# A change to a kernel

A Trainium2 kernel in raw Bass. Each change is traced through the code before it is run; then its result is given, and at the end why.

## The inputs

From the reference program:

~~~python
kernel_name = 'mk_vit_tower_postln_d2_tok_img1024_r4_68bce4'
~~~

The reference program's inputs, by name, type and shape:

~~~text
x: float32 [16, 3, 96, 96]
L0_tok_W: float32 [768, 256]
L0_tok_b: float32 [256]
L0_attn_Wq: float32 [256, 256]
L0_attn_Wk: float32 [256, 256]
L0_attn_Wv: float32 [256, 256]
L0_attn_Wo: float32 [256, 256]
L0_attn_bo: float32 [256]
L0_attn_rel_emb: float32 [32, 16]
L0_ffn_gate_w: bfloat16 [32, 256]
L0_ffn_bias: float32 [32]
L0_ffn_W1: bfloat16 [32, 256, 128]
L0_ffn_W3: bfloat16 [32, 256, 128]
L0_ffn_W2: bfloat16 [32, 128, 256]
L0_ffn_sw1: bfloat16 [128, 256]
L0_ffn_sw3: bfloat16 [128, 256]
L0_ffn_sw2: bfloat16 [256, 128]
L1_attn_w_qkv: float32 [768, 256]
L1_attn_w_out: float32 [256, 256]
L1_attn_b_out: float32 [256]
L1_ffn_phi_w: float32 [2048, 256]
L1_ffn_phi_b: float32 [2048]
L1_ffn_expert_w: float32 [64, 256, 256]
L1_ffn_expert_b: float32 [64, 256]
~~~

## The kernel

This version passes the check below. Parts that the changes do not touch are left out, as marked.

~~~python
from contextlib import ExitStack
import concourse.bass as bass
from concourse import mybir
ALU = mybir.AluOpType
ACT = mybir.ActivationFunctionType
AX = mybir.AxisListType
F32 = mybir.dt.float32
F16 = mybir.dt.float16
BF16 = mybir.dt.bfloat16
U32 = mybir.dt.uint32
I32 = mybir.dt.int32
P = 128
NIMG, SEQ = 16, 36
TOK = NIMG * SEQ
D = 256
KD = D // P
TILES = -(-TOK // P)
TPAD = TILES * P
LAST = TOK - (TILES - 1) * P
HEADS, DH = 16, 16
HH = HEADS // KD
GROUP = NIMG // 2
GT = GROUP * SEQ
SLOT = 64
PAIRS = NIMG // 2
PATCH_K = 768 // P
NEXP, TOPK, CAP = 32, 4, 256
CHUNKS = [(0, 256), (256, TOK - 256)]
SE, SP = 64, 32
NP_ = SE * SP
NPT = NP_ // P
HALF = NP_ // 2
PAIRS_OF_SLOTS = NPT // 2
EPS = 1e-5
TURNED = ((0, 2 * P), (2 * P, TPAD))
SCALE = DH ** -0.5
MOE_W = 2 * KD * P + D
MOE_CHUNK = 3
PARTS = 4
MOE_LAG = 4
BIAS_FIRST = 6
PHI_FIRST = 36
UNITS = 2 * (NEXP + 1)
EW_SLOTS = 32
C_SCALE = 1024.0
W_SCALE = 256.0
SPLIT = ((0, 0), (0, 1), (1, 0))
EW_DMA = 2
BUCKETS = 32
CF = {}
CB = {}
_at = 0
for _n, _w in (("ident", P), ("head", HH), ("cmask", SEQ), ("keep", SEQ), ("ones32", 32), ("iota", NEXP),
               ("cos", SEQ), ("sin", SEQ)):
    CF[_n] = (_at, _w)
    _at += _w
CF_W = _at
_at = 0
for _n, _w in (("before", P), ("ones", P), ("bucket", SEQ + SLOT - 1)):
    CB[_n] = (_at, _w)
    _at += _w
CB_W = _at + _at % 2
class Chain:
    def __init__(self, eng, sem):
        self.eng, self.sem, self.n = eng, sem, 0
    def mark(self, ins):
        ins.then_inc(self.sem, 1)
        self.n += 1
        return self.n
    def need(self, n):
        self.eng.wait_ge(self.sem, n)
    def link(self, ins):
        self.need(self.mark(ins))
def build(nc, a, out):
    ctx = ExitStack()
    with ctx:
        def sb(name, shape, dt=F32):
            return ctx.enter_context(nc.sbuf_tensor("sb_" + name, shape, dt))
        def sem(name):
            return ctx.enter_context(nc.semaphore(name))
        bank = [ctx.enter_context(nc.psum_tensor(f"bank{i}", [P, 512], F32)) for i in range(8)]
        cf = sb("cf", [P, CF_W])
        cb = sb("cb", [P, CB_W], BF16)
        c = {n: cf[:, o:o + w] for n, (o, w) in CF.items()}
        cbv = {n: cb[:, o:o + w] for n, (o, w) in CB.items()}
        ident = c["ident"]
        spare = sb("spare", [P, 2])
        tokb = sb("tokb", [P, KD])
        attn_b = sb("attn_b", [P, D])
        route_b = sb("route_b", [P, NEXP])
        relp = sb("relp", [96, HEADS], BF16)
        relf = sb("relf", [BUCKETS, 2, HEADS])
        gate_w = sb("gate_w", [P, KD, NEXP], BF16)
        aw = sb("aw", [P, 6, KD, D])
        phi = sb("phi", [P, KD, NP_])
        h = sb("h", [P, TILES, D])
        hT = sb("hT", [P, KD, TPAD])
        xhi = sb("xhi", [P, KD, TPAD], F16)
        xlo = sb("xlo", [P, KD, TPAD], F16)
        stats = sb("stats", [P, 8, 6])
        mv = sb("mv", [P, 8, 2])
        ln = sb("ln", [P, 5, 8])
        ew = sb("ew", [P, EW_SLOTS, KD, D])
        moe_slots = -(-(NEXP + 1) * MOE_W // (2 * KD * D))
        ew_first = EW_SLOTS - moe_slots
        moe_w = ew[:, ew_first:, :, :].rearrange("p a b c -> p (a b c)").bitcast(BF16)[:, 0:(NEXP + 1) * MOE_W]
        moe_w = moe_w.rearrange("p (e w) -> p e w", w=MOE_W)
        R1 = 24800
        r1 = sb("r1", [P, R1])
        def carve(at, *shape):
            n = 1
            for s in shape:
                n *= s
            v = r1[:, at:at + n]
            assert at + n <= R1, (at, shape)
            if len(shape) > 1:
                names = "abcdef"[:len(shape)]
                v = v.rearrange("p (" + " ".join(names) + ") -> p " + " ".join(names),
                                **{x: s for x, s in zip(names[1:], shape[1:])})
            return v
        patches = carve(0, PATCH_K, TOK)
        tokw = carve(PATCH_K * TOK, PATCH_K, D)
        BD = carve(0, 4, GROUP, HH, SEQ)
        at = 4 * GROUP * HH * SEQ
        Vbd = carve(at, NIMG, HEADS // 2, 32); at += NIMG * HEADS // 2 * 32
        xTi = carve(at, KD, NIMG, SLOT); at += KD * NIMG * SLOT
# ... lines 127 to 133 left out
        PT = carve(at, 2, HEADS // 2, 2, SEQ); at += 2 * HEADS * SEQ
# ... lines 135 to 157 left out
        L = carve(at, TILES, NP_); at += TILES * NP_
        Eb = carve(at, 3, HALF)
        Dp = carve(at + 3 * HALF, 3 * HALF).bitcast(F16).rearrange("p (b j n) -> p b j n", b=3, j=2)
        CT = carve(at, 2 * NPT * P).bitcast(F16).rearrange("p (b j n t) -> p b j n t", b=2, j=2, n=NPT)
        at += 2 * NPT * P
        ebr = [None, carve(at, NPT // 2, D)]; at += NPT // 2 * D
        XTt = carve(at, 2, 2, KD, P); at += 4 * KD * P
        Yt = carve(at, NPT, D); at += NPT * D
# ... lines 166 to 168 left out
        smC = carve(at, TILES, 3, SP); at += 3 * TILES * SP
        Xs = Yt
        AW_SLOTS, PHI_SLOTS, BIAS_SLOTS = 6, NP_ // D, NP_ // (2 * KD * D)
        PARTS_AT = 8
        UPPER_AT = PARTS_AT + PHI_SLOTS
        def slot_floats(e0, e1):
            return ew[:, e0:e1].rearrange("p a b c -> p (a b c)")
# ... lines 176 to 180 left out
        PHI_E = PARTS_AT - BIAS_SLOTS
        UPPER_E = PHI_E + PHI_SLOTS
        AW_E = UPPER_E + EW_SLOTS - UPPER_AT
        PARTS_E = AW_E + AW_SLOTS
        AGAIN = PARTS_E + BIAS_SLOTS + PHI_SLOTS
        def expert_at(e, n=1):
            e %= AGAIN
            for first, place, at in ((PARTS_E + BIAS_SLOTS, ew, PARTS_AT), (PARTS_E, ew, 0), (AW_E, aw, 0),
                                     (UPPER_E, ew, UPPER_AT), (PHI_E, phi_slots, 0), (0, ew, BIAS_SLOTS)):
                if e >= first:
                    return place[:, at + e - first:at + e - first + n]
        def units_below(slot):
            return 2 * -(-(slot - ew_first) * KD * D * 2 // MOE_W)
        gT_dram = nc.dram_tensor("gT_scratch", [NEXP, TOK], F32, kind="Internal").ap()
        S = {}
        def s(name):
            if name not in S:
                S[name] = sem(name)
            return S[name]
# ... lines 200 to 218 left out
        def tiles(t):
            return P if t < TILES - 1 else LAST
        def rows(b, t):
            return bank[b + t // 2][:, (t % 2) * D:(t % 2 + 1) * D]
        def eighth(q):
            return q // 4, slice(q % 4 * 512, (q % 4 + 1) * 512)
        def piece(g, dh):
            return dh * 2 + g
# ... lines 227 to 259 left out
            def load_experts(e0, e1):
                for e in range(e0, e1, EW_DMA):
                    i = e // EW_DMA
                    if i >= len(ld_ew):
                        sp.wait_ge(ld_ew[i % len(ld_ew)], 16)
                    sp.dma_start(expert_at(e, EW_DMA).rearrange("p n k h -> p (n k) h"),
                                 ewd[:, e:e + EW_DMA].rearrange("p n k h -> p (n k) h")).then_inc(ld_ew[i % len(ld_ew)], 16)
            def slot_bias(hf):
                for j in range(4):
                    sp.dma_start(ebr[hf][32 * j:32 * j + 32].rearrange("p n d -> p (n d)"),
                                 a["expert_b"][j, hf * NPT // 2 * D:(hf + 1) * NPT // 2 * D]
                                 .partition_broadcast(32)).then_inc(ld_eb[hf], 16)
# ... lines 272 to 298 left out
        def _(pe):
            mm = nc.tensor.matmul
            def proj(b, w, g, dh, src=hT):
                for k in range(KD):
                    m = mm(bank[b][:, 0:GT], aw[:, w, k, dh * P:(dh + 1) * P], src[:, k, g * GT:(g + 1) * GT],
                           start=(k == 0), stop=(k == KD - 1))
                return m
            def values(w, b, signal, first=0):
                for j in range(2):
                    for k in range(KD):
                        m = mm(bank[first + b][:, j * D:(j + 1) * D],
                               xTi[:, k, 4 * b + 2 * j:4 * b + 2 * j + 2, :].rearrange("p i t -> p (i t)"),
                               aw[:, w, k, :], start=(k == 0), stop=(k == KD - 1), skip_group_check=True)
                m.then_inc(s(signal), 1)
            def out_proj(w, signal):
                for t in range(TILES):
                    for k in range(KD):
                        m = mm(rows(0, t), oT[:, k, t * P:(t + 1) * P], aw[:, w, k, :],
                               start=(k == 0), stop=(k == KD - 1), skip_group_check=True)
                    m.then_inc(s(signal), 1)
            def turn(base):
                for t in range(TILES):
                    pe.wait_ge(s("ln_ok"), base + t + 1)
                    for dh in range(KD):
                        to = bank[3 + dh][:, t * P:(t + 1) * P] if t < 2 else bank[5 + dh][:, (t - 2) * P:(t - 1) * P]
                        m = nc.tensor.transpose(to, h[:, t, dh * P:(dh + 1) * P], ident)
                    if t in (1, TILES - 1):
                        m.then_inc(s("lnT_mm"), 1)
# ... lines 327 to 381 left out
            def turn0(i):
                pe.wait_ge(s("p_ok"), i + 1)
                if i == 0:
                    pe.wait_ge(s("v_sb_a"), 4)
                    pe.wait_ge(s("v_sb_d"), 4)
                if i >= 1:
                    pe.wait_ge(s("pt_ok"), i)
                for hp in range(HEADS // 2):
                    m = nc.tensor.transpose(bank[4 + hp // 4][:, (hp % 4) * P:(hp % 4 + 1) * P],
                                            Pb[:, i % 2, hp].rearrange("p a b -> p (a b)"), ident)
                m.then_inc(s("tr_mm"), 1)
            def apply0(i):
                pe.wait_ge(s("pt_ok"), i + 1)
                if i >= 2:
                    pe.wait_ge(s("oT_ok"), i - 1)
                for im in range(2):
                    for hp in range(HEADS // 2):
                        m = mm(bank[6 + i % 2][32 * (hp % 4):32 * (hp % 4) + 32,
                                              (hp // 4) * 2 * SEQ + im * SEQ:(hp // 4) * 2 * SEQ + (im + 1) * SEQ],
                               Vbd[:, 2 * i + im, hp, :], PT[:, i % 2, hp, im, :],
                               start=True, stop=True, skip_group_check=True)
                m.then_inc(s("av_mm"), 1)
# ... lines 404 to 431 left out
            def queue_places():
                pe.wait_ge(s("mask_ok"), 1)
                for t in range(TILES):
                    for j in range(t + 1):
                        m = mm(bank[7][:, t * NEXP:(t + 1) * NEXP], cbv["before" if j == t else "ones"],
                               maskb[:, j, :], start=(j == 0), stop=(j == t), skip_group_check=True)
                m.then_inc(s("pos_mm"), 1)
            def turn_gates():
                pe.wait_ge(s("g_ok"), 1)
                for t in range(TILES):
                    b, o = (7, t * P) if t < 4 else (0, 0)
                    m = nc.tensor.transpose(bank[b][0:NEXP, o:o + P], rsc[:, 5, t, :], ident)
                m.then_inc(s("gT_mm"), 1)
# ... lines 445 to 552 left out
            def gather(u):
                hf, t = u // TILES, u % TILES
                pe.wait_ge(s("dl_ok"), u + 1)
                if u == 0:
                    pe.wait_ge(s("hl_ok"), 1)
                if u == TILES:
                    pe.wait_ge(s("xt_sb"), 4)
                k = tiles(t)
                for n in range(8):
                    for i, j in SPLIT:
                        m = mm(bank[4 + n // 2][:, (n % 2) * D:(n % 2 + 1) * D],
                               Dp[0:k, u % 3, i, n * P:(n + 1) * P], hp[0:k, t, j, :],
                               start=(t == 0 and n % 2 == 0 and i + j == 0), stop=(t == TILES - 1 and i == 1),
                               skip_group_check=True)
                m.then_inc(s("xt_mm"), 1)
            def slots_in(m):
                pe.wait_ge(s("xtan"), 2 * m + 2)
                if m >= 2:
                    pe.wait_ge(s("xtT_sb"), m - 1)
                for i in range(2):
                    for k in range(KD):
                        o = (i * KD + k) * P
                        x = nc.tensor.transpose(bank[m % 2][:, o:o + P], Xs[:, 2 * m + i, k * P:(k + 1) * P], ident)
                x.then_inc(s("xtT_mm"), 1)
            def slots_out(m):
                pe.wait_ge(s("xtT_sb"), m + 1)
                if m >= 2:
                    pe.wait_ge(s("yt_sb"), m - 1)
                for e in range(8 * m, 8 * m + 8, EW_DMA):
                    i = e // EW_DMA
                    pe.wait_ge(ld_ew[i % len(ld_ew)], 16 * (i // len(ld_ew) + 1))
                for i in range(2):
                    for k in range(KD):
                        for j in range(4):
                            x = mm(bank[2 + m % 2][32 * j:32 * j + 32, i * D:(i + 1) * D],
                                   XTt[:, m % 2, i, k, 32 * j:32 * j + 32], expert_at(8 * m + 4 * i + j)[:, 0, k, :],
                                   start=(k == 0), stop=(k == KD - 1), skip_group_check=True)
                x.then_inc(s("yt_mm"), 1)
            def turn_weights(t):
                if t == 0:
                    pe.wait_ge(s("xt_sb"), 8)
                pe.wait_ge(s("nC"), t + 1)
                for b in range(4):
                    if t >= 1:
                        pe.wait_ge(s("ct_lo"), 4 * (t - 1) + b + 1)
                    for q in range(4):
                        n = 4 * b + q
                        m = nc.tensor.transpose(bank[4 + b][:, q * P:(q + 1) * P], L[:, t, n * P:(n + 1) * P], ident)
                    m.then_inc(s("ct_mm"), 1)
            def combine(t):
                pe.wait_ge(s("ct_sb"), 4 * (t + 1))
                pe.wait_ge(s("ct_lo"), 4 * (t + 1))
                if t == 0:
                    pe.wait_ge(s("yh_ok"), 4)
                    pe.wait_ge(s("yl_ok"), 4)
                    pe.wait_ge(s("yt_sb"), PAIRS_OF_SLOTS)
                    pe.wait_ge(s("xtT_sb"), PAIRS_OF_SLOTS)
                if t >= 2:
                    pe.wait_ge(s("y_sb"), t - 1)
                k = tiles(t)
                for n in range(NPT):
                    for i, j in SPLIT:
                        m = mm(bank[t % 2][0:k, 0:D], CT[:, t % 2, i, n, 0:k], Yp[:, n, j, :],
                               start=(n == 0 and i + j == 0), stop=(n == NPT - 1 and i == 1))
                m.then_inc(s("y_mm"), 1)
            for u in range(2 * TILES + 3):
                if u < 2 * TILES - 1:
                    logits(u)
                if u == 2 * TILES - 2:
                    logits(u + 1)
                if u >= 3:
                    gather(u - 3)
            pe.wait_ge(s("l_sb"), 4 * TILES)
            for m in range(PAIRS_OF_SLOTS + 1):
                if m == PAIRS_OF_SLOTS - 1:
                    turn_weights(0)
                if m < PAIRS_OF_SLOTS:
                    slots_in(m)
                if m > 0:
                    slots_out(m - 1)
            for t in range(1, TILES + 1):
                if t < TILES:
                    turn_weights(t)
                combine(t - 1)
        @block.scalar
        def _(act):
            A = nc.scalar.activation
            def scaled_copies(to, src):
                for hd in range(HH):
                    m = A(to[:, :, hd, :], src, ACT.Copy, scale=c["head"][:, hd:hd + 1])
                return m
            def values_evac(b, im, signal, first=0):
                v = bank[first + b][64 * im:64 * im + 64, :].rearrange("p (j h a d) -> p j h a d", j=2, a=2, d=DH)
                for par in range(2):
                    to = Vbd[64 * par:64 * par + 64, 4 * b:4 * b + 4].rearrange("p (j i) h d -> p j i h d", i=2)
                    m = A(to[:, :, im, :, DH * par:DH * par + DH], v[:, :, :, par, :], ACT.Copy)
                m.then_inc(s(signal), 1)
            roots = [0]
            def std(t0, t1):
                roots[0] += 1
                act.wait_ge(s("var_ok"), roots[0])
                A(ln[:, 1, t0:t1], ln[:, 0, t0:t1], ACT.Sqrt).then_inc(s("std_ok"), 1)
            def high_rows(n):
                for i, (c0, c1) in enumerate(TURNED):
                    act.wait_ge(s("lnT_mm"), 2 * n - 1 + i)
                    for dh in range(KD):
                        A(xhi[:, dh, c0:c1], bank[3 + 2 * i + dh][:, 0:c1 - c0], ACT.Copy).then_inc(s("xhi_ok"), 1)
            def warm(f):
                A(spare[:, 1:2], spare[:, 0:1], f)
            act.wait_ge(s("spare_ok"), 1)
            act.wait_ge(s("ld_const"), 96)
            for i in range(4):
                dh, g = i // 2, i % 2
                act.wait_ge(s("hT_mm"), i + 1)
                A(hT[:, dh, g * GT:(g + 1) * GT], bank[i][:, 0:GT], ACT.Identity,
                  bias=tokb[:, dh:dh + 1]).then_inc(s("hT_sb"), 1)
            for i in range(4):
                dh, g = i // 2, i % 2
# ... lines 671 to 673 left out
                A(pads[:, 0, dh, g * GROUP:(g + 1) * GROUP, 0:SEQ],
                  bank[i][:, 0:GT].rearrange("p (i t) -> p i t", i=GROUP), ACT.Copy, scale=SCALE).then_inc(s("q_sb"), 1)
            for g in range(2):
                act.wait_ge(s("k_mm"), 2 * g + 2)
# ... lines 678 to 682 left out
            def evac_pt(i):
                act.wait_ge(s("tr_mm"), i + 1)
                if i >= 2:
                    act.wait_ge(s("av_mm"), i - 1)
                for b in range(2):
                    m = A(PT[:, i % 2, 4 * b:4 * b + 4],
                          bank[4 + b][:, :].rearrange("p (h i q) -> p h i q", h=4, i=2)[:, :, :, 0:SEQ], ACT.Copy)
                m.then_inc(s("pt_ok"), 1)
# ... lines 691 to 703 left out
            def unit(u):
                return u % 2, CHUNKS[u % 2][1]
            def silu(u):
                act.wait_ge(s("ab_mm"), u + 1)
                if u >= 2:
                    act.wait_ge(s("p1_ok"), u - 1)
                A(act_s[:, u % 2, 0:unit(u)[1]], bank[3 + 2 * (u % 2)][:, 0:unit(u)[1]], ACT.Silu)\
                    .then_inc(s("silu_ok"), 1)
            def high(u):
                act.wait_ge(s("m_ok"), u + 1)
                if u >= PARTS:
                    act.wait_ge(s("w2_used"), u - PARTS + 1)
                n = unit(u)[1]
                A(parts[:, u % PARTS, 0, 0:n], act_m[:, u % 3, 0:n], ACT.Copy).then_inc(s("hi_ok"), 1)
            def middle(u):
                act.wait_ge(s("rest_ok"), u + 1)
                n = unit(u)[1]
                A(parts[:, u % PARTS, 1, 0:n], act_r[:, u % 2, 0:n], ACT.Copy).then_inc(s("mid_ok"), 1)
            for u in range(UNITS + 2):
# ... lines 723 to 732 left out
                if u in range(PHI_FIRST, PHI_FIRST + 16, 2):
                    k, o = eighth((u - PHI_FIRST) // 2)
                    if u == PHI_FIRST:
                        act.wait_ge(s("ld_phi"), 32)
                        act.wait_ge(s("w2_used"), units_below(UPPER_AT))
                    A(phip[:, 0, k, o], phi[:, k, o], ACT.Copy, scale=W_SCALE).then_inc(s("phi_hi"), 1)
            std(0, 2)
            std(2, 5)
# ... lines 741 to 744 left out
            def plain1(u):
                src = Qs[:, 1, u, :].rearrange("p (i t) -> p i t", i=GROUP)
                scaled_copies(BD[:, 2 * u + 1], src).then_inc(s("q1a_ok"), 1)
# ... lines 748 to 764 left out
            for st in range(16):
                act.wait_ge(s("s1_mm"), st + 1)
                if st >= 3:
                    act.wait_ge(s("av1_mm"), st - 2)
                for kind in range(2):
                    m = A(E1[:, st % 3, kind].rearrange("p a b c -> p (a b c)"),
                          bank[2 * (st % 2) + kind][:, 0:288], ACT.Exp, scale=SCALE)
                m.then_inc(s("e1_ok"), 1)
            std(0, 2)
            std(2, 5)
            warm(ACT.Exp)
            high_rows(3)
            A(hp[:, :, 0, :], h[:, :, :], ACT.Copy).then_inc(s("hh_ok"), 1)
            def exp_c(t):
                act.wait_ge(s("sC"), t + 1)
                A(L[:, t, :], L[:, t, :], ACT.Exp).then_inc(s("eC"), 1)
            def slots_tanh(n):
                if n % 8 == 0:
                    act.wait_ge(s("xln"), n // 8 + 1)
                i = n % 8
                A(Xs[:, n, :], Xs[:, n, :], ACT.Tanh, bias=ln[:, 4, i:i + 1], scale=ln[:, 2, i:i + 1])\
                    .then_inc(s("xtan"), 1)
            def slots_turned(m):
                act.wait_ge(s("xtT_mm"), m + 1)
                if m >= 2:
                    act.wait_ge(s("yt_mm"), m - 1)
                A(XTt[:, m % 2].rearrange("p i a b -> p (i a b)"), bank[m % 2][:, :], ACT.Copy)\
                    .then_inc(s("xtT_sb"), 1)
            def slots_high(q):
                act.wait_ge(s("yt_sb"), 2 * q + 2)
                n = slice(4 * (q % 2), 4 * (q % 2) + 4)
                A(Yp[:, 4 * q:4 * q + 4, 0, :], ebr[q // 2][:, n, :], ACT.Copy).then_inc(s("yh_ok"), 1)
            def weights_turned(t):
                for b in range(4):
                    act.wait_ge(s("ct_mm"), 4 * t + b + 1)
                    if t >= 2 and b == 0:
                        act.wait_ge(s("y_mm"), t - 1)
                    A(CT[:, t % 2, 0, 4 * b:4 * b + 4].rearrange("p a b -> p (a b)"), bank[4 + b][:, :],
                      ACT.Copy, scale=C_SCALE).then_inc(s("ct_sb"), 1)
            def logits_out(u):
                hf, t = u // TILES, u % TILES
                for q in range(2):
                    o = hf * HALF + q * 512
                    act.wait_ge(s("l_mm"), 2 * u + q + 1)
                    A(L[:, t, o:o + 512], bank[(2 * u + q) % 4][:, :], ACT.Copy, scale=1.0 / W_SCALE)\
                        .then_inc(s("l_sb"), 1)
            def exp_d(u):
                act.wait_ge(s("sD"), u + 1)
                A(Eb[:, u % 3, :], Eb[:, u % 3, :], ACT.Exp).then_inc(s("eD"), 1)
            def high_d(u):
                act.wait_ge(s("nD"), u + 1)
                if u >= 3:
                    act.wait_ge(s("xt_mm"), u - 2)
                A(Dp[:, u % 3, 0, :], Eb[:, u % 3, :], ACT.Copy, scale=C_SCALE).then_inc(s("dh_ok"), 1)
            for u in range(2 * TILES + 2):
                if u < 2 * TILES:
                    logits_out(u)
                if 1 <= u <= 2 * TILES:
                    exp_d(u - 1)
                if u >= 2:
                    high_d(u - 2)
            for m in range(-1, PAIRS_OF_SLOTS):
                if m >= 0:
                    slots_turned(m)
                if m + 1 < PAIRS_OF_SLOTS:
                    slots_tanh(2 * m + 2)
                    slots_tanh(2 * m + 3)
                if m == 0:
                    exp_c(0)
                if m == 3:
                    slots_high(0)
                if m == 4:
                    exp_c(1)
                if m == PAIRS_OF_SLOTS - 2:
                    weights_turned(0)
            slots_high(1)
            slots_high(2)
            exp_c(2)
            slots_high(3)
            for t in range(1, TILES):
                if t + 2 < TILES:
                    exp_c(t + 2)
                weights_turned(t)
            std(0, 4)
            std(4, 5)
        @block.vector
        def _(dve):
            V = nc.vector
            ch = Chain(dve, s("dve_chain"))
            link = ch.link
            def layernorm(signal, counts, groups, k_last):
                for b0, b1 in groups:
                    for b in range(b0, b1):
                        dve.wait_ge(s(signal), counts[b])
                        w, k = (2, P) if b < 2 else (1, k_last)
                        link(V.tensor_tensor(
                            h[0:k, 2 * b:2 * b + w, :], bank[b][0:k, 0:w * D].rearrange("p (t d) -> p t d", t=w),
                            h[0:k, 2 * b:2 * b + w, :], ALU.add))
                        for t in range(2 * b, 2 * b + w):
                            m = V.bn_stats(stats[:, t, :], h[:, t, :])
                    link(m)
                    normed(2 * b0, min(2 * b1, TILES), "ln_ok")
            roots = [0]
            def normed(t0, t1, signal):
                for t in range(t0, t1):
                    m = V.bn_aggr(mv[:, t, :], stats[:, t, :])
                link(m)
                roots[0] += 1
                V.tensor_scalar(ln[:, 0, t0:t1], mv[:, t0:t1, 1], EPS, None, ALU.add).then_inc(s("var_ok"), 1)
                dve.wait_ge(s("std_ok"), roots[0])
                link(V.reciprocal(ln[:, 2, t0:t1], ln[:, 1, t0:t1]))
                newton_step(t0, t1)
                for t in range(t0, t1):
                    V.tensor_scalar(h[:, t, :], h[:, t, :], mv[:, t, 0:1], ln[:, 2, t:t + 1], ALU.subtract,
                                    ALU.mult).then_inc(s(signal), 1)
            def turned(n):
                for i, (c0, c1) in enumerate(TURNED):
                    dve.wait_ge(s("lnT_mm"), 2 * n - 1 + i)
                    V.tensor_copy(hT[:, 1, c0:c1], bank[4 + 2 * i][:, 0:c1 - c0]).then_inc(s("lnT_sb"), 1)
            high_count = [0]
            def low_rows():
                for i, (c0, c1) in enumerate(TURNED):
                    for dh in range(KD):
                        high_count[0] += 1
                        dve.wait_ge(s("xhi_ok"), high_count[0])
                        V.tensor_tensor(xlo[:, dh, c0:c1], bank[3 + 2 * i + dh][:, 0:c1 - c0], xhi[:, dh, c0:c1],
                                        ALU.subtract).then_inc(s("lnT_sb"), 1)
            def newton_step(t0, t1):
                v, y, x = ln[:, 0, t0:t1], ln[:, 2, t0:t1], ln[:, 3, t0:t1]
                link(V.tensor_tensor(x, y, y, ALU.mult))
                link(V.scalar_tensor_tensor(x, x, -0.5, v, ALU.mult, ALU.mult))
                link(V.scalar_tensor_tensor(y, x, 1.5, y, ALU.add, ALU.mult))
            def values_evac(b, im, signal, first=0):
                v = bank[first + b][64 * im:64 * im + 64, :].rearrange("p (j h a d) -> p j h a d", j=2, a=2, d=DH)
                for par in range(2):
                    to = Vbd[64 * par:64 * par + 64, 4 * b:4 * b + 4].rearrange("p (j i) h d -> p j i h d", i=2)
                    m = V.tensor_copy(to[:, :, im, :, DH * par:DH * par + DH], v[:, :, :, par, :])
                m.then_inc(s(signal), 1)
            def expand(to, src):
                return V.tensor_tensor(to, src.unsqueeze(2).broadcast_to([P, GROUP, HH, SEQ]),
                                       c["head"].unsqueeze(1).unsqueeze(3).broadcast_to([P, GROUP, HH, SEQ]),
                                       ALU.mult)
            V.memset(spare[:, :], 1.0).then_inc(s("spare_ok"), 1)
            V.memset(hT[:, :, TOK:TPAD], 0.0).then_inc(s("hT_zero"), 1)
# ... lines 909 to 917 left out
            for hf in range(2):
                k0 = hf * (SEQ // 2)
                m = V.tensor_tensor(
                    bias0[:, :, k0:k0 + SEQ // 2],
                    bank[6 + hf][:, 0:SEQ // 2 * HEADS].rearrange("p (k h) -> p h k", h=HEADS),
                    c["cmask"][:, k0:k0 + SEQ // 2].unsqueeze(1).broadcast_to([P, HEADS, SEQ // 2]), ALU.add)
            m.then_inc(s("bias_ok"), 1)
            for i in range(3):
                dve.wait_ge(s("h_tr"), i + 1)
                w = 2 if i < 2 else 1
                V.tensor_tensor(h[:, 2 * i:2 * i + w, :],
                                bank[4 + i % 2][:, 0:w * D].rearrange("p (t d) -> p t d", t=w),
                                attn_b[:, :].unsqueeze(1).broadcast_to([P, w, D]), ALU.add).then_inc(s("h_res"), 1)
            dve.wait_ge(s("hT_mm"), 4)
            for g in range(2):
# ... lines 933 to 935 left out
            def add0(i):
                dve.wait_ge(s("sc_mm"), i + 1)
                if i >= 3:
                    dve.wait_ge(s("p_ok"), i - 2)
                for dh in range(KD):
                    m = V.tensor_tensor(S0[:, i % 3, 8 * dh:8 * dh + 8, :],
                                        bank[2 * (i % 2) + dh][:, 0:288].rearrange("p (h k) -> p h k", h=8),
                                        bias0[:, 8 * dh:8 * dh + 8, :], ALU.add)
                m.then_inc(s("sc_free"), 1)
                dve.wait_ge(s("sc_free"), i + 1)
                V.tensor_reduce(sm0[:, i % 3, 0, :], S0[:, i % 3], AX.X, ALU.max).then_inc(s("mx_ok"), 1)
            def sum0(i):
                dve.wait_ge(s("exp_ok"), i + 1)
                link(V.tensor_reduce(sm0[:, i % 3, 1, :], S0[:, i % 3], AX.X, ALU.add))
                V.reciprocal(sm0[:, i % 3, 2, :], sm0[:, i % 3, 1, :]).then_inc(s("rs_ok"), 1)
            def out0(i):
                dve.wait_ge(s("av_mm"), i + 1)
                V.tensor_copy(oT[:, :, 2 * i * SEQ:2 * (i + 1) * SEQ],
                              bank[6 + i % 2][:, 0:4 * SEQ].rearrange("p (a b) -> p a b", a=KD)).then_inc(s("oT_ok"), 1)
# ... lines 955 to 989 left out
            link(V.tensor_scalar(rsc[:, 6], bank[7][:, 0:TILES * NEXP].rearrange("p (t e) -> p t e", t=TILES),
                                 float(CAP), None, ALU.is_lt))
            V.tensor_tensor(rsc[:, 5], rsc[:, 4], rsc[:, 6], ALU.mult).then_inc(s("g_ok"), 1)
            def product(u):
                n = CHUNKS[u % 2][1]
                dve.wait_ge(s("silu_ok"), u + 1)
                if u >= 2:
                    dve.wait_ge(s("m_ok"), u - 1)
                V.tensor_tensor(act_p[:, u % 2, 0:n], bank[4 + 2 * (u % 2)][:, 0:n], act_s[:, u % 2, 0:n],
                                ALU.mult).then_inc(s("p1_ok"), 1)
            def rest(u):
                n = CHUNKS[u % 2][1]
                dve.wait_ge(s("hi_ok"), u + 1)
                V.tensor_tensor(act_r[:, u % 2, 0:n], act_m[:, u % 3, 0:n], parts[:, u % PARTS, 0, 0:n],
                                ALU.subtract).then_inc(s("rest_ok"), 1)
            def low_part(u):
                n = CHUNKS[u % 2][1]
                dve.wait_ge(s("mid_ok"), u + 1)
                V.tensor_tensor(parts[:, u % PARTS, 2, 0:n], act_r[:, u % 2, 0:n], parts[:, u % PARTS, 1, 0:n],
                                ALU.subtract).then_inc(s("parts_ok"), 1)
            def split_phi(u):
# ... lines 1011 to 1017 left out
                if 0 <= step < 28:
# ... lines 1019 to 1023 left out
                    if step == 0:
                        link(V.tensor_scalar(b, b, W_SCALE / 32, None, ALU.mult))
                    elif step in (2, 5):
                        link(V.tensor_tensor(b, b, part, ALU.subtract))
# ... lines 1028 to 1042 left out
            def by_image(v):
                return v.rearrange("p (i t) -> p i t", i=GROUP)
            for n in range(8):
# ... lines 1046 to 1053 left out
                swapped, turned_x = by_image(rt[:, n % 2, 0]), by_image(rt[:, n % 2, 1])
                V.tensor_tensor(turned_x, src, c["cos"].unsqueeze(1).broadcast_to([P, GROUP, SEQ]), ALU.mult)
                link(V.stream_shuffle(swapped, src, swap))
                link(V.tensor_tensor(swapped, swapped, c["sin"].unsqueeze(1).broadcast_to([P, GROUP, SEQ]), ALU.mult))
                V.tensor_tensor(to, turned_x, swapped, ALU.add).then_inc(s("rope_ok"), 1)
            dve.wait_ge(s("zero_ok"), 6)
            for j in range(4):
                dve.wait_ge(s("v1_mm"), j + 1)
                values_evac(j, 1, "v1_d", 4)
            def plain1(u):
                dve.wait_ge(s("s1_mm"), 4 * (u - 1))
                expand(BD[:, 2 * (u % 2) + 1], Qs[:, 1, u, :].rearrange("p (i t) -> p i t", i=GROUP))\
                    .then_inc(s("q1d_ok"), 1)
            def out1(st):
                u, j = st // 4, st % 4
                g, dh = u // 2, u % 2
                dve.wait_ge(s("av1_mm"), st + 1)
                link(V.reciprocal(dn1[:, st % 2, :], bank[5 + 2 * (st % 2)][:, 0:2 * SEQ]))
                o = (g * GROUP + 2 * j) * SEQ
                V.tensor_tensor(oT[:, dh, o:o + 2 * SEQ], bank[4 + 2 * (st % 2)][:, 0:2 * SEQ], dn1[:, st % 2, :],
                                ALU.mult).then_inc(s("o1_ok"), 1)
            for st in range(17):
                if st >= 1:
# ... lines 1077 to 1080 left out
            for t in range(TILES):
                m = V.tensor_tensor(h[:, t, :], h[:, t, :], attn_b[:, :], ALU.add)
            link(m)
            layernorm("wo1_mm", (2, 4, 5), ((0, 1), (1, 3)), P)
            low_rows()
            def max_c(t, hf):
                V.tensor_reduce(smC[:, t, 2 * hf, :],
                                L[:, t, hf * HALF:(hf + 1) * HALF].rearrange("p (n s) -> p s n", s=SP), AX.X,
                                ALU.max).then_inc(s("pC"), 1)
                if hf:
                    dve.wait_ge(s("pC"), TILES + t + 1)
                    V.tensor_tensor(smC[:, t, 0, :], smC[:, t, 0, :], smC[:, t, 2, :], ALU.max).then_inc(s("mC"), 1)
            def sum_c(t):
                dve.wait_ge(s("eC"), t + 1)
                link(V.tensor_reduce(smC[:, t, 1, :], L[:, t, :].rearrange("p (n s) -> p s n", s=SP), AX.X,
                                     ALU.add))
                return ch.mark(V.reciprocal(smC[:, t, 1, :], smC[:, t, 1, :]))
            def norm_c(t, summed):
                ch.need(summed)
                V.tensor_tensor(L[:, t, :].rearrange("p (n s) -> p n s", s=SP),
                                L[:, t, :].rearrange("p (n s) -> p n s", s=SP),
                                smC[:, t, 1, :].unsqueeze(1).broadcast_to([P, SE, SP]),
                                ALU.mult).then_inc(s("nC"), 1)
            def max_d(u):
                hf, t = u // TILES, u % TILES
                dve.wait_ge(s("l_sb"), 2 * u + 2)
                V.tensor_reduce(smD[:, u % 2, 0, :],
                                L[:, t, hf * HALF:(hf + 1) * HALF].rearrange("p (n s) -> p n s", s=SP), AX.X,
                                ALU.max).then_inc(s("mD"), 1)
            def sum_d(u):
                dve.wait_ge(s("eD"), u + 1)
                if u >= 2:
                    dve.wait_ge(s("nD"), u - 1)
                link(V.tensor_reduce(smD[:, u % 2, 1, :], Eb[:, u % 3].rearrange("p (n s) -> p n s", s=SP), AX.X,
                                     ALU.add))
                V.reciprocal(smD[:, u % 2, 1, :], smD[:, u % 2, 1, :]).then_inc(s("rD"), 1)
            def low_d(u):
                dve.wait_ge(s("dh_ok"), u + 1)
                V.scalar_tensor_tensor(Dp[:, u % 3, 1, :], Eb[:, u % 3, :], C_SCALE, Dp[:, u % 3, 0, :], ALU.mult,
                                       ALU.subtract).then_inc(s("dl_ok"), 1)
            def slots_clip(hf):
                dve.wait_ge(s("xt_mm"), TILES * (hf + 1))
                for b in range(4):
                    V.tensor_scalar(Xs[:, 8 * hf + 2 * b:8 * hf + 2 * b + 2, :],
                                    bank[4 + b][:, :].rearrange("p (n d) -> p n d", n=2), -33000.0 * C_SCALE, 65000.0 * C_SCALE,
                                    ALU.max, ALU.min).then_inc(s("xt_sb"), 1)
            def slots_stats(n0, n1):
                dve.wait_ge(s("xt_sb"), 4 * (n0 // 8 + 1))
                for n in range(n0, n1):
                    m = V.bn_stats(stats[:, n % 8, :], Xs[:, n, :])
                return ch.mark(m)
            def slots_variance(hf, last):
                ch.need(last)
                for n in range(8):
                    m = V.bn_aggr(mv[:, n, :], stats[:, n, :])
                link(m)
                link(V.tensor_scalar(ln[:, 0, 0:8], mv[:, 0:8, 1], EPS * C_SCALE ** 2, None, ALU.add))
            def slots_norm(hf):
                guess = ln[:, 2, 0:8].bitcast(I32)
                link(V.tensor_scalar(guess, ln[:, 0, 0:8].bitcast(I32), 1, None, ALU.logical_shift_right))
                link(V.tensor_scalar(guess, guess, -1, 0x5F3759DF, ALU.mult, ALU.add))
                for _ in range(3):
                    newton_step(0, 8)
                V.scalar_tensor_tensor(ln[:, 4, 0:8], mv[:, 0:8, 0], -1.0, ln[:, 2, 0:8], ALU.mult, ALU.mult)\
                    .then_inc(s("xln"), 1)
            def slots_out(m):
                hf = m // 4
                dve.wait_ge(s("yt_mm"), m + 1)
                if m % 4 == 0:
                    dve.wait_ge(ld_eb[hf], 64)
                b = ebr[hf][:, 2 * (m % 4):2 * (m % 4) + 2, :].rearrange("p n d -> p (n d)")
                V.tensor_tensor(b, bank[2 + m % 2][:, :], b, ALU.add).then_inc(s("yt_sb"), 1)
            for u in range(2 * TILES + 2):
                if u == TILES + 3:
                    slots_clip(0)
                if u < 2 * TILES:
                    max_d(u)
                if 1 <= u <= 2 * TILES:
                    sum_d(u - 1)
                if u >= 2:
                    low_d(u - 2)
                if u < 2 * TILES:
                    max_c(u % TILES, u // TILES)
                if u == 2 * TILES:
                    last = slots_stats(0, 8)
            slots_variance(0, last)
            slots_norm(0)
            def weights_low(t):
                for b in range(4):
                    dve.wait_ge(s("ct_sb"), 4 * t + b + 1)
                    n = slice(4 * b, 4 * b + 4)
                    V.scalar_tensor_tensor(CT[:, t % 2, 1, n].rearrange("p a b -> p (a b)"), bank[4 + b][:, :],
                                           C_SCALE, CT[:, t % 2, 0, n].rearrange("p a b -> p (a b)"), ALU.mult,
                                           ALU.subtract).then_inc(s("ct_lo"), 1)
            slots_clip(1)
            for m in range(PAIRS_OF_SLOTS // 2):
                slots_out(m)
                if m < 2:
                    last = slots_stats(8 + 4 * m, 12 + 4 * m)
                if m == 1:
                    slots_variance(1, last)
                if m == 2:
                    slots_norm(1)
            summed = sum_c(0)
            slots_out(4)
            norm_c(0, summed)
            slots_out(5)
            summed = sum_c(1)
            slots_out(6)
            weights_low(0)
            slots_out(7)
            norm_c(1, summed)
            norm_c(2, sum_c(2))
            for t in range(TILES):
                k = tiles(t)
                if t + 1 < TILES:
                    weights_low(t + 1)
                if t + 3 < TILES:
                    norm_c(t + 3, sum_c(t + 3))
                dve.wait_ge(s("y_mm"), t + 1)
                V.scalar_tensor_tensor(h[0:k, t, :], bank[t % 2][0:k, 0:D], 1.0 / C_SCALE, h[0:k, t, :], ALU.mult,
                                       ALU.add).then_inc(s("y_sb"), 1)
                dve.wait_ge(s("y_sb"), t + 1)
                m = V.bn_stats(stats[:, t, :], h[:, t, :])
                if t == TILES - 2:
                    link(m)
                    normed(0, t + 1, "fin_ok")
            link(m)
            normed(TILES - 1, TILES, "fin_ok")
        @block.gpsimd
        def _(pool):
            G = nc.gpsimd
# ... lines 1213 to 1222 left out
            def bcast(v):
                return v.unsqueeze(2).broadcast_to([P, HEADS, SEQ])
            def norm0(i):
                pool.wait_ge(s("rs_ok"), i + 1)
                if i >= 2:
                    pool.wait_ge(s("tr_mm"), i - 1)
                G.tensor_tensor(Pb[:, i % 2].rearrange("p a b c -> p (a b) c")[:, :, 0:SEQ], S0[:, i % 3],
                                bcast(sm0[:, i % 3, 2, :]), ALU.mult).then_inc(s("p_ok"), 1)
            for i in range(PAIRS + 1):
                if i < PAIRS:
# ... lines 1233 to 1237 left out
            for u in range(UNITS):
# ... lines 1239 to 1246 left out
                G.tensor_tensor(act_m[:, u % 3, 0:n], act_p[:, u % 2, 0:n], gbc[:, (e - 1) % 3, t0:t0 + n],
                                ALU.mult).then_inc(s("m_ok"), 1)
            pool.wait_ge(s("w2_used"), UNITS)
            G.memset(pads[:, :, :, :, SEQ:SLOT], 0.0).then_inc(s("zero_ok"), 1)
# ... lines 1251 to 1256 left out
            def rotated1(u):
                if u >= 2:
                    pool.wait_ge(s("s1_mm"), 4 * (u - 1))
                pool.wait_ge(s("rope_ok"), (1, 3, 2, 4)[u])
                src = Qs[:, 0, u, :].rearrange("p (i t) -> p i t", i=GROUP)
                G.tensor_tensor(BD[:, 2 * (u % 2)], src.unsqueeze(2).broadcast_to([P, GROUP, HH, SEQ]),
                                c["head"].unsqueeze(1).unsqueeze(3).broadcast_to([P, GROUP, HH, SEQ]),
                                ALU.mult).then_inc(s("q1p_ok"), 1)
            rotated1(0)
            rotated1(1)
            for st in range(16):
                pool.wait_ge(s("e1_ok"), st + 1)
                v = E1[:, st % 3, 0].rearrange("p a b c -> p (a b) c")
                G.tensor_tensor(v, v, c["keep"].unsqueeze(1).broadcast_to([P, 8, SEQ]), ALU.mult)\
                    .then_inc(s("e1m_ok"), 1)
                if st % 4 == 3 and st < 8:
                    rotated1(st // 4 + 2)
            def by_expert(v):
                return v.rearrange("p (n s) -> p n s", s=SP)
            def sub_d(u):
                hf, t = u // TILES, u % TILES
                pool.wait_ge(s("mD"), u + 1)
                if u >= 3:
                    pool.wait_ge(s("dl_ok"), u - 2)
                G.tensor_tensor(by_expert(Eb[:, u % 3]), by_expert(L[:, t, hf * HALF:(hf + 1) * HALF]),
                                smD[:, u % 2, 0, :].unsqueeze(2).broadcast_to([P, HALF // SP, SP]),
                                ALU.subtract).then_inc(s("sD"), 1)
            def norm_d(u):
                pool.wait_ge(s("rD"), u + 1)
                G.tensor_tensor(by_expert(Eb[:, u % 3]), by_expert(Eb[:, u % 3]),
                                smD[:, u % 2, 1, :].unsqueeze(2).broadcast_to([P, HALF // SP, SP]),
                                ALU.mult).then_inc(s("nD"), 1)
            def sub_c(t):
                pool.wait_ge(s("mC"), t + 1)
                pool.wait_ge(s("sD"), TILES + t + 1)
                G.tensor_tensor(by_expert(L[:, t, :]), by_expert(L[:, t, :]),
                                smC[:, t, 0, :].unsqueeze(1).broadcast_to([P, SE, SP]),
                                ALU.subtract).then_inc(s("sC"), 1)
# ... lines 1295 to 1301 left out
            def slots_low(q):
                pool.wait_ge(s("yh_ok"), q + 1)
                n = slice(4 * (q % 2), 4 * (q % 2) + 4)
                G.tensor_tensor(Yp[:, 4 * q:4 * q + 4, 1, :], ebr[q // 2][:, n, :], Yp[:, 4 * q:4 * q + 4, 0, :],
                                ALU.subtract).then_inc(s("yl_ok"), 1)
# ... lines 1307 to 1310 left out
def vit_tower(nc, *args):
    build(nc, dict(zip(NAMES, args[:-1])), args[-1])
NAMES = ["patches", "tok_w", "tok_b", "wq0", "wk0", "wv0", "wo0", "bo0", "rel_emb", "gate_w", "route_b", "moe_w",
# ... lines 1314 to 1317 left out
    def f(n):
        return cf[:, CF[n][0]:CF[n][0] + CF[n][1]]
    def b(n):
        return cb[:, CB[n][0]:CB[n][0] + CB[n][1]]
# ... lines 1322 to 1345 left out
def kernel(**inputs):
# ... lines 1347 to 1353 left out
    def expert(w1, w3, w2):
        n = w1.shape[0]
        up = [w.reshape(n, KD, P, P).transpose(0, 2, 1, 3).reshape(n, P, KD * P) for w in (w1, w3)]
        return _np.concatenate(up + [w2], axis=2)
# ... lines 1358 to 1378 left out
    for name in NAMES:
        v = _np.ascontiguousarray(host[name])
        arrays[f"in_{name}_dram"] = v
        args.append(nc.dram_tensor(f"in_{name}_dram", v.shape, _mybir.dt.from_np(v.dtype), kind="ExternalInput").ap())
    out = nc.dram_tensor("out_0_dram", (TOK, D), _mybir.dt.float32, kind="ExternalOutput").ap()
# ... lines 1384 to 1387 left out
~~~

## The check

Each version is built for the chip and then run in the instruction-level simulator with its race detector on. The run must end, and the outputs must be finite and agree with the reference within bounds. A version can fail by a data race, a semaphore race, a deadlock, NaN or inf, wrong values, a read of memory that it has not written, or a refusal by the build. The simulator fills memory that was never written with NaN and refuses most reads of bytes that still belong to an earlier tile.

## Change 1, to the kernel above

~~~diff
--- before.py
+++ after.py
@@ -38,6 +38,7 @@
 MOE_CHUNK = 3
 PARTS = 4
 MOE_LAG = 4
+TURN_AT = 6
 BIAS_FIRST = 6
 PHI_FIRST = 36
 UNITS = 2 * (NEXP + 1)
@@ -624,7 +625,7 @@
                     gather(u - 3)
             pe.wait_ge(s("l_sb"), 4 * TILES)
             for m in range(PAIRS_OF_SLOTS + 1):
-                if m == PAIRS_OF_SLOTS - 1:
+                if m == TURN_AT:
                     turn_weights(0)
                 if m < PAIRS_OF_SLOTS:
                     slots_in(m)
@@ -829,17 +830,16 @@
                 if m + 1 < PAIRS_OF_SLOTS:
                     slots_tanh(2 * m + 2)
                     slots_tanh(2 * m + 3)
-                if m == 0:
-                    exp_c(0)
-                if m == 3:
+                if m in (0, 3):
+                    exp_c(m // 3)
+                if m == 2:
                     slots_high(0)
                 if m == 4:
-                    exp_c(1)
-                if m == PAIRS_OF_SLOTS - 2:
+                    slots_high(1)
+                if m == TURN_AT - 1:
                     weights_turned(0)
-            slots_high(1)
+            exp_c(2)
             slots_high(2)
-            exp_c(2)
             slots_high(3)
             for t in range(1, TILES):
                 if t + 2 < TILES:
@@ -1159,12 +1159,14 @@
                     sum_d(u - 1)
                 if u >= 2:
                     low_d(u - 2)
-                if u < 2 * TILES:
+                if u < 2 * TILES - 2:
                     max_c(u % TILES, u // TILES)
                 if u == 2 * TILES:
                     last = slots_stats(0, 8)
             slots_variance(0, last)
             slots_norm(0)
+            max_c(TILES - 2, 1)
+            max_c(TILES - 1, 1)
             def weights_low(t):
                 for b in range(4):
                     dve.wait_ge(s("ct_sb"), 4 * t + b + 1)
@@ -1173,23 +1175,16 @@
                                            C_SCALE, CT[:, t % 2, 0, n].rearrange("p a b -> p (a b)"), ALU.mult,
                                            ALU.subtract).then_inc(s("ct_lo"), 1)
             slots_clip(1)
-            for m in range(PAIRS_OF_SLOTS // 2):
+            slots_variance(1, slots_stats(8, 16))
+            slots_norm(1)
+            for m in range(PAIRS_OF_SLOTS):
                 slots_out(m)
-                if m < 2:
-                    last = slots_stats(8 + 4 * m, 12 + 4 * m)
-                if m == 1:
-                    slots_variance(1, last)
-                if m == 2:
-                    slots_norm(1)
-            summed = sum_c(0)
-            slots_out(4)
-            norm_c(0, summed)
-            slots_out(5)
-            summed = sum_c(1)
-            slots_out(6)
-            weights_low(0)
-            slots_out(7)
-            norm_c(1, summed)
+                if m in (0, 3):
+                    summed = sum_c(m // 3)
+                if m in (1, 4):
+                    norm_c(m // 3, summed)
+                if m == TURN_AT - 1:
+                    weights_low(0)
             norm_c(2, sum_c(2))
             for t in range(TILES):
                 k = tiles(t)
~~~

### Trace

1. Hunks in order.
- Constant `TURN_AT = 6`.
- PE: `turn_weights(0)` moves from m = 7 to m = 6 (banks 4-7; `nC`, `xt_sb`, `ct_mm`).
- ACT: `exp_c(0)` at m = 0 and `exp_c(1)` at m = 3; `slots_high(0)` at m = 2; `slots_high(1)` at m = 4; `weights_turned(0)` at m = 5; `exp_c(2)` before `slots_high(2)`.
- DVE: the last two second-half `max_c` calls (t = 3, 4) move after `slots_norm(0)` (`L`, `smC`, `pC`, `mC`).
- DVE: statistics, variance and norm of the second half (`stats`, `mv`, `ln`, `xln`) all move before `slots_out(0)`. `sum_c`, `norm_c` and `weights_low(0)` are placed inside one loop over m = 0..7.

2. PE, `turn_weights(0)` at m = 6. It waits `xt_sb` >= 8, so banks 4-7 have been read by both clips, and `nC` >= 1, which comes from `norm_c(0)` at DVE m = 1. At PE m = 6, `slots_out(4)` has been issued and `slots_out(5)` has not. Does DVE need `yt_mm` 6 before it gives `nC` 1? DVE m = 1 needs only `yt_mm` 2, from PE m = 2. No cycle here.

3. ACT loop.
- m = 0: `slots_turned(0)`, tanh 2 and 3, then `exp_c(0)`, which waits `sC` 1, which waits `mC` 1. `max_c(0,1)` ran in the DVE loop at u = 5.
- m = 2: `slots_high(0)` waits `yt_sb` 2. DVE gives it at its m = 1, after `sum_c(0)`, which needs `eC` 1; ACT gave that at m = 0. PE's `slots_out(1)` needs `xtT_sb` 2, given at ACT m = 1, and `slots_in(2)` before it needs `xtan` 6, from tanh 4 and 5 at ACT m = 1.
- m = 3: `exp_c(1)` waits `sC` 2.
- m = 4: `slots_high(1)` waits `yt_sb` 4, i.e. DVE `slots_out(3)`, which precedes `sum_c(1)`. It needs `yt_mm` 4, whose PE instruction follows `slots_in(4)` (`xtan` 10, tanh 8 and 9 at ACT m = 3). These are earlier on ACT.
- m = 5: `weights_turned(0)` waits `ct_mm` 1..4, from PE m = 6. Before that PE needs `slots_in(5)` (`xtan` 12, tanh 10 and 11 at ACT m = 4) and `slots_out(4)` (`xtT_sb` 5). Both are earlier.

4. DVE m = 5: `slots_out(5)` waits `yt_mm` 6. PE gives it at m = 6 after `turn_weights(0)` and `slots_in(6)`, which waits `xtan` 14. Tanh 12 and 13 stand before `weights_turned(0)` at ACT m = 5, so this is met. `weights_low(0)` then waits `ct_sb` 1..4, given by ACT m = 5. `norm_c(2, sum_c(2))` waits `eC` 3 from `exp_c(2)`, which follows ACT m = 7 and waits for Pool's `sub_c(2)`. Pool's order of `sub_c` against `slots_low` is in the left-out lines 1295-1301 and 1307-1310. No deadlock is shown by the printed lines.

5. Moved `max_c`. Counts: `pC` goes 1..5 for hf = 0, then 6..8 in the loop, then 9 and 10. `max_c(3,1)` waits `pC` >= 5 + 3 + 1 = 9 and `max_c(4,1)` waits 10, each met by its own increment. The order of the `mC` increments stays 1..5. They read `L[:, 3]` and `L[:, 4]`; the last `max_d` waited `l_sb` 20, and the writer that modifies `L[:, 3]` is `sub_c(3)`, behind `mC` 4. The first-half maxima for t = 3, 4 ran at u = 3, 4. Nothing here is unordered.

6. `slots_clip(1)` waits `xt_mm` >= 10. `gather(9)` needs `dl_ok` 10 (`low_d(9)` at u = 11) and, at u = 5 of gather, `xt_sb` 4 from `slots_clip(0)` at DVE u = 8. This place is unchanged apart from the two maxima in front. It writes `Xs` slots 8-15; ACT's tanh is on slots 0-7 at that time, which are other bytes.

7. `slots_stats(8, 16)` waits `xt_sb` >= 8 and writes `stats[:, 0:8]`. The readers of the old contents are the `bn_aggr` of `slots_variance(0)`, on the same engine and followed by `link(m)`, so they have completed. `slots_variance(1)` needs the mark, then rewrites `mv` and `ln[:, 0]`. Does ACT read either of these during tanh? Tanh takes `bias=ln[:, 4, i:i + 1], scale=ln[:, 2, i:i + 1]`, so rows 0 and 3 and `mv` are DVE-only here.

8. `slots_norm(1)` writes `guess = ln[:, 2, 0:8]`, then row 2 three times through `newton_step`, then row 4. ACT's `slots_tanh(0..7)` read exactly `ln[:, 4, i]` and `ln[:, 2, i]` with the first half's values, behind `xln` >= 1. What makes DVE wait until those reads end? In the kernel before the change, `slots_norm(1)` stood after `slots_out(2)`, which waits `yt_mm` >= 3. PE's `slots_out(2)` is issued in m = 3, after `slots_in(3)` with `pe.wait_ge(s("xtan"), 2 * m + 2)` = 8. So tanh 0..7 were complete before row 2 was rewritten.

9. In the new order the DVE waits between the `xln` 1 increment and the first write of row 2 are: `pC` 9 and 10 (its own), `xt_mm` 10, `xt_sb` 8 (its own) and `dve_chain` (its own). `xt_mm` 10 comes from PE's last gather, issued before the loop with `slots_in`; it says nothing of `xtan`. DVE never waits `xtan` itself. No path leads from tanh 0..7 to this write.

10. Run by hand: ACT performs tanh 0 and 1 at m = -1, 2 and 3 at m = 0, 4 and 5 at m = 1, 6 and 7 at m = 2. `slots_turned(2)`, ahead of tanh 6 and 7, needs `yt_mm` >= 1, and `exp_c(0)` of 2048 elements also lies between. DVE meanwhile does two maxima, four clips, eight statistics and the variance, and no wait for ACT, then writes row 2. The engines are independent processors, and the Trainium skill's overview calls unsynced access to the same memory a real hazard. Depending on timing, tanh 4..7 take second-half scale and shift, giving wrong values too.

11. Could the second `xln` increment cure it? `slots_tanh(8)` waits `xln` 2, which orders only DVE to ACT for later reads. The missing direction is ACT's read before DVE's write, and `xln` does not carry it.

12. Remaining places: `ln[:, 2]` is next written by `normed` near the end, behind `y_mm`, long after all tanh. `slots_out(0)` still waits `ld_eb[0]` 64. `norm_c(1, summed)` at m = 4 uses the mark made at m = 3, so the chain is intact. `combine` still waits `yh_ok` 4 and `yl_ok` 4. No new operand form appears, and no space is added.

13. Weighing: the deadlock candidates close on the printed lines. The unordered rewrite of `ln[:, 2, 0:8]` and `ln[:, 4, 0:8]` against the tanh reads is present on every schedule, since no wait separates them. Wrong values would only follow from the same fault. The forecast is that the race detector reports DVE's write in `slots_norm(1)` against ACT's reads in `slots_tanh`.

Verdict before the run: it fails with a data race (chance of passing: 4 in 100).

### Result

The version failed with a data race.

~~~text
RaceCondition: Single-core race (core 0)
WRITE(sb_ln) without proper synchronization with prior op READ(sb_ln) which is Activation instruction #390, but this WRITE is only synchronized with Activation instructions through #389.
Prior Instruction I-4275 : ACT Activation wait:S[xln]>=1 out=[dt.float32@sb_r1_set+17408:[[24800, 128], [1, 256]]] in=[dt.float32@sb_r1_set+17408:[[24800, 128], [1, 256]], dt.float32@sb_ln_set+32:[[40, 128], [1, 1]], dt.float32@sb_ln_set+16:[[40, 128], [1, 1]], 0] func=ActivationFunctionType.Tanh  update:S[xtan]++1
Current Instruction I-5570 : DVE TensorScalarPtr wait:S[dve_chain]>=153 out=[dt.int32@sb_ln_set+16:[[40, 128], [1, 8]]] in=[dt.int32@sb_ln_set:[[40, 128], [1, 8]], 1] op0=AluOpType.logical_shift_right reverse0=False op1=AluOpType.bypass reverse1=False apply_transpose=False is_tensor_scalar_addr=False is_scalar_tensor_tensor=False is_tensor_tensor_scan=False negate_second_output=False  update:S[dve_chain]++1
~~~

## Trying a fix

Steps 8 and 9 found it: ACT #390 is `slots_tanh(0)`, reading `ln` at +32 and +16; the DVE write at +16 is the `logical_shift_right` of `slots_norm(1)`. DVE needs `xtan` >= 8 there, covering rows 2 and 4 and leaving the early statistics and new order intact.

~~~diff
--- before.py
+++ after.py
@@ -1177,4 +1177,5 @@
             slots_clip(1)
             slots_variance(1, slots_stats(8, 16))
+            dve.wait_ge(s("xtan"), 8)
             slots_norm(1)
             for m in range(PAIRS_OF_SLOTS):
~~~

The wait puts tanh 0 to 7 before every write of rows 2 and 4; tanh 8 follows `xln` 2, hence the wait. A cycle is the new risk, but ACT reaches tanh 7 before `slots_high(0)`, needing only `yt_mm` 1 and `sC` 1, neither behind `slots_norm(1)`. What remains is Pool's left-out order, where `sub_c(2)` is likely ahead of `slots_low(2)`, and memory shared by `Yp` under the earlier `slots_high`. Chance of passing: 86 in 100.

The patched version passed the check.

The pass confirms that the wait for `xtan` 8 closes the race without a deadlock in the simulator; the patched version was not run on a chip. The patch cures the fault and holds back only what follows it: `slots_stats(8, 16)` and `slots_variance(1)` stand before the wait, while `slots_norm(1)` and DVE's later instructions wait for tanh 7. "needing only `yt_mm` 1 and `sC` 1" omits `xln` 1 and `slots_turned(2)`'s `xtT_mm` 3. Pool's order and `Yp`'s memory were guesses at left-out lines.

## Why change 1 failed

The deciding rule, that another engine's reads of a buffer must be ordered before its rewrite, here by a wait, comes from the code and the message. Before the change `yt_mm` 3 supplied that wait, through PE's `slots_in(3)` and its `xtan` 8. The Trainium skill's overview calls unsynced access by independent engines a real hazard, so a chip can give wrong values when a late tanh takes second-half values (not run).

The trace in hindsight. The forecast was right, by the right cause. Steps 8 and 9 decided it: the lost `yt_mm` 3 wait and the remaining waits recount correctly, and the message confirms the pair, with tanh 0 as the read.

Step 5 holds: the writer that modifies `L[:, 3]` behind `mC` 4 is Pool's `sub_c(3)`, as it says.

Step 4 left Pool's order of `sub_c` and `slots_low` to unprinted lines. The patched version keeps change 1's order, so its pass settles that doubt for the simulator. Step 10's wrong values in tanh 4 to 7 remain not run. No second fault showed.

To carry over. When a rewrite of a shared buffer is moved earlier past another engine's handshakes, check which of the skipped waits implied that the old values had been read, and look for a path from the last reader to the first new write.
